# A change to a kernel

A Trainium2 kernel in Tile for eight cores. Each change is traced through the code before it is run; then its result is given, and at the end why.

## The inputs

From the reference program:

~~~python
kernel_name = 'mk_sandwich_d2_jaxref_r8_561d0c'
~~~

The reference program's inputs, by name, type and shape, before any split over the cores:

~~~text
L0_attn_x: bfloat16 [16, 512, 128]
L0_attn_q_w: bfloat16 [128, 128]
L0_attn_k_w: bfloat16 [128, 128]
L0_attn_v_w: bfloat16 [128, 128]
L0_attn_out_w: bfloat16 [128, 128]
L0_attn_out_b: bfloat16 [128]
L0_ffn_w1_w: bfloat16 [512, 128]
L0_ffn_w1_s: bfloat16 [512]
L0_ffn_w2_w: bfloat16 [512, 128]
L0_ffn_w2_s: bfloat16 [512]
L0_ffn_h1_w: bfloat16 [512, 512]
L0_ffn_h1_s: bfloat16 [512]
L0_ffn_h2_w: bfloat16 [512, 512]
L0_ffn_h2_s: bfloat16 [512]
L0_ffn_w3_w: bfloat16 [128, 512]
L0_ffn_w3_s: bfloat16 [128]
L1_attn_w_qkv: bfloat16 [128, 384]
L1_attn_w_out: bfloat16 [128, 128]
L1_ffn_gate_w: bfloat16 [8, 128]
L1_ffn_shared_gate: bfloat16 [256, 128]
L1_ffn_shared_up: bfloat16 [256, 128]
L1_ffn_shared_down: bfloat16 [128, 256]
L1_ffn_r_gate: bfloat16 [8, 256, 128]
L1_ffn_r_up: bfloat16 [8, 256, 128]
L1_ffn_r_down: bfloat16 [8, 128, 256]
~~~

## The kernel

This version passes the check below. Parts that the changes do not touch are left out, as marked.

~~~python
import numpy as np
from concourse import mybir
f16 = mybir.dt.float16
f32 = mybir.dt.float32
bf16 = mybir.dt.bfloat16
AF = mybir.ActivationFunctionType
ALU = mybir.AluOpType
AX = mybir.AxisListType
EPS = 1e-5
SCALE = 1.0 / np.sqrt(8.0)
def input_shard_spec():
    return {"L0_attn_x": (("core_a", "core_b", "hbm"), None, None)}
# ... lines 13 to 41 left out
def kernel(tc, ins, outs):
# ... lines 43 to 47 left out
    blob = np.concatenate(
        [ident_np, np.eye(128) - 1.0 / 128, triu, np.ones((128, 384)), K1, K2, V1, V2, Q1, Q2, T1, T2], axis=1
    ).astype(np.float16)
    cblob = nc.inline_tensor(blob, name="cblob")
    p = np.arange(128)
    small = np.zeros((128, 16), np.float32)
# ... lines 54 to 56 left out
    small[:, 4] = -0.5
    small[:, 8:16] = np.arange(8)[None, :]
    sblob = nc.inline_tensor(small, name="sblob")
    from contextlib import ExitStack
    with ExitStack() as es:
# ... lines 62 to 68 stand in the diff
        self.shape, self.dt, self.name, self.bufs, self.kind = shape, dt, name, bufs, kind
        self.t = None
        self.left = 0
# ... lines 72 to 84 stand in the diff
        o.alts = eng if isinstance(eng, list) else [(eng, cost)]
# ... lines 86 to 91 stand in the diff
                deps.add(self.lastw[k])
            o.ready = max(o.ready, self.avail.get(k, 0.0))
        for k in w:
            if k in self.lastw:
                deps.add(self.lastw[k])
            deps.update(self.readers.get(k, ()))
        for k in r:
            self.readers.setdefault(k, []).append(o)
        for k in w:
            self.lastw[k] = o
            self.readers[k] = []
        deps.discard(o)
        o.deps = deps
        o.nd = len(deps)
        for d in deps:
            d.users.append(o)
        lts = []
        for k in list(r) + list(w):
            lt = k if isinstance(k, LT) else (k[0] if isinstance(k, tuple) and isinstance(k[0], LT) else None)
            if lt is not None and lt.bufs is not None and lt not in lts:
                lts.append(lt)
        o.lts = lts
        for lt in lts:
            lt.left += 1
        self.ops.append(o)
        return o
def schedule(rec, alpha, stats=None):
    ops = rec.ops
# ... lines 120 to 126 stand in the diff
    live, alive = {}, set()
    free_at = {}
    pend = sorted([o for o in ops if nd[o.i] == 0], key=key)
    now = 0.0
    tfree = {}
# ... lines 132 to 134 left out
    order = []
    state = {"tbl": None, "lock": None}
    end = 0.0
    import heapq
    nleft = {}
    def can_alloc(o):
        need = {}
        tot = 0
        for lt in o.lts:
            if lt in alive:
                continue
            g = lt.kind if lt.kind else lt.name
            need[g] = need.get(g, 0) + 1
            cap = CAPS[lt.kind] if lt.kind else lt.bufs
            if live.get(g, 0) + need[g] > cap:
# ... lines 150 to 156 stand in the diff
    while n < len(ops):
        while releases and releases[0][0] <= now:
            _, _, lt = heapq.heappop(releases)
            live[lt.kind if lt.kind else lt.name] -= 1
        progress = False
        idle = {e for e in ("PE", "ACT", "DVE", "POOL", "SP") if tfree.get(e, 0.0) <= now}
        nxt = []
        for o in pend:
            if not idle:
                break
            es = [(e, c) for e, c in o.alts if e in idle]
            if not es:
                continue
# ... lines 170 to 176 stand in the diff
                continue
            if not can_alloc(o):
                continue
            for lt in o.lts:
                if lt not in alive:
# ... lines 182 to 184 left out
                    live[g] = live.get(g, 0) + 1
            if e == "ACT" and o.tbl and o.tbl != state["tbl"]:
                c = c + TBL
                state["tbl"] = o.tbl
            if o.lock:
                state["lock"] = o.lock[0] if o.lock[1] else None
            fin = now + c
# ... lines 192 to 194 left out
            end = max(end, done)
# ... lines 196 to 228 left out
        stats.update(end=end, busy=busy)
    return order
def record(K, chunks):
    R = Rec()
    op = R.op
    for name, (t,) in AVAIL.items():
        R.avail[K[name]] = t
    R.avail[(K["xb"], 0)] = 3000.0
    R.avail[(K["xb"], 1)] = 5200.0
    xb, x, xo, sm, ident = K["xb"], K["x"], K["xo"], K["sm"], K["idt"]
    chunk_of = {t: q for q, ts in enumerate(chunks) for t in ts}
    last_q = len(chunks) - 1
    def ident_ap():
        return K["idt"][:, 0:128]
    def Cm_ap():
# ... lines 244 to 275 stand in the diff
            for i in range(n):
                nc.tensor.transpose(pt[:, i, :], xns[i][:], ident_ap())
        op("PE", 120 * n, fnT, r=xns + [ident], w=[pt], chunk=q)
        def fnE(nc, e):
            if evac == "DVE":
                nc.vector.tensor_copy(out=dst(), in_=pt[:, 0:n, :])
            else:
                nc.scalar.copy(out=dst(), in_=pt[:, 0:n, :])
        op(evac, 60 + 107 * n, fnE, r=[pt], w=dkeys, chunk=q)
# ... lines 285 to 292 stand in the diff
                nc.vector.scalar_tensor_tensor(
                    out=(dst or x)[:, t, :], in0=y[:, i, :], scalar=rs[:, i:i + 1],
                    in1=(src or x)[:, t, :], op0=ALU.mult, op1=ALU.add)
            op("DVE", 265, fn, r=[(y, i), rs, skey(t) if skey else (x, t)], w=[((dst or x), t)], chunk=q)
    xnT, Qp, Kp, Va = K["xnT"], K["Qp"], K["Kp"], K["Va"]
    def l0_proj(b):
        tiles = list(range(4 * b, 4 * b + 4))
        q = chunk_of[4 * b]
        first = b == 0
        pre_ln_T(q, tiles, lambda: xnT[b][:].rearrange("p (n c) -> p n c", n=4), [xnT[b]], xb, lambda t: (xb, t // 4), first, "DVE" if first else "ACT")
        if first:
            for dn, sn in (("WkP", "kT"), ("WqP", "qT")):
                def fn(nc, e, dn=dn, sn=sn):
                    nc.vector.tensor_copy(out=K[dn][:, :, :, 0:16], in_=K[sn][:].rearrange("p o (s i c) -> p (o s) i c", s=2, i=4))
                op("DVE", 110, fn, r=[K[sn]], w=[K[dn]], chunk=q)
        for s in range(2):
            for wn, kind in (("WkP", "k"), ("WqP", "q")):
                ps = psm()
                def fn(nc, e, s=s, wn=wn, ps=ps):
                    nc.tensor.matmul(ps[:], lhsT=K[wn][:, s, :, :].rearrange("p i c -> p (i c)"), rhs=xnT[b][:], start=True, stop=True)
                op("PE", 430, fn, r=[K[wn], xnT[b]], w=[ps], chunk=q)
                if kind == "q":
                    def fn(nc, e, s=s, ps=ps):
                        (nc.vector.tensor_copy if first else nc.scalar.copy)(out=Qp[b][s][:], in_=ps[:])
                    op("DVE" if first else "ACT", 600 if first else 480, fn, r=[ps], w=[Qp[b][s]], chunk=q)
                else:
                    for a in range(2):
                        def fn(nc, e, s=s, a=a, ps=ps):
                            nc.scalar.activation(Kp[b][s][a][:], ps[:], AF.Identity, scale=sm[:, a:a + 1], bias=sm[:, 2 + a:3 + a])
                        op("ACT", 665, fn, r=[ps, sm], w=[Kp[b][s][a]], chunk=q)
        pv = psm()
        def fn(nc, e):
            for i in range(4):
                nc.tensor.matmul(pv[:, i * 128:(i + 1) * 128], lhsT=xnT[b][:, i * 128:(i + 1) * 128], rhs=K["vT"][:, 0, :], start=True, stop=True)
        op("PE", 450, fn, r=[xnT[b], K["vT"]], w=[pv], chunk=q)
        def fn(nc, e):
            nc.scalar.copy(out=Va[b][:, :, :, 0:8], in_=pv[:].rearrange("p (n h d) -> p n h d", n=4, d=8))
        op("ACT", 500, fn, r=[pv], w=[Va[b]], chunk=q)
    def heads(k):
        s, a = k // 4, (k // 2) % 2
        return [(s * 8 + i * 2 + a, s, a, i) for i in (2 * (k % 2), 2 * (k % 2) + 1)]
    def attention(t):
# ... lines 335 to 340 stand in the diff
            def fn(nc, e, hs_=hs_, pss=pss):
                for (h, s, a, i), pS in zip(hs_, pss):
# ... lines 343 to 353 stand in the diff
        mp = LT([128, 16], f32, "mp", bufs=2)
        m = LT([128, 16], f32, "m", bufs=2)
        df = LT([128, 16], f32, "df", bufs=3)
        mg = K["mneg"][t % 2]
        def fn(nc, e):
            nc.vector.tensor_reduce(out=mp[:], in_=bm[:, :, 0:7], axis=AX.X, op=ALU.max)
# ... lines 360 to 366 stand in the diff
            for s in range(2):
                nc.tensor.matmul(pq[:, s, :], lhsT=K["WqP"][:, s, :, :].rearrange("p i c -> p (i c)"), rhs=xnT[b][:, tl * 128:(tl + 1) * 128], start=True, stop=False)
                nc.tensor.matmul(pq[:, s, :], lhsT=mg[:, s, :, :].rearrange("p i c -> p (i c)"), rhs=ident_ap(), start=False, stop=True)
        op("PE", 450, fn, r=[mg, xnT[b], K["WqP"]], w=[pq], chunk=q)
        def fn(nc, e):
            nc.scalar.copy(out=Qa[:], in_=pq[:])
        op("ACT", 270, fn, r=[pq], w=[Qa], chunk=q)
        ef = LT([128, 16], f32, "ef", bufs=3)
        def fn(nc, e):
# ... lines 376 to 381 stand in the diff
            def fn(nc, e, hs_=hs_, pTs=pTs):
                for kt in range(4):
                    for j, (h, s, a, i) in enumerate(hs_):
# ... lines 385 to 391 stand in the diff
                def fn(nc, e, P=P, j=j, pTs=pTs):
                    nc.scalar.activation(P[:], pTs[j][:], AF.Exp, scale=float(SCALE))
                op("ACT", 480, fn, r=[pTs[j]], w=[P], chunk=q, tbl="exp")
                Ps.append(P)
            for j in range(2):
                h = hs_[j][0]
# ... lines 398 to 404 stand in the diff
        def fn(nc, e):
# ... lines 406 to 412 stand in the diff
        op("PE", 150, fn, r=[o], w=[pt], chunk=q)
        oTs = LT([128, 128], f16, "oTs", bufs=2)
        def fn(nc, e):
            nc.scalar.copy(out=oTs[:], in_=pt[:])
        op("ACT", 160, fn, r=[pt], w=[oTs], chunk=q)
        py = psm("M", (128, 1, 128))
# ... lines 419 to 425 stand in the diff
        def fn(nc, e):
            nc.vector.tensor_copy(out=scf[:], in_=sc[:])
            nc.vector.tensor_scalar(out=K["s1h"][:], in0=scf[:, 0:4], scalar1=0.5, scalar2=None, op0=ALU.mult)
            nc.vector.tensor_tensor(out=K["s12"][:], in0=K["s1h"][:], in1=scf[:, 4:8], op=ALU.mult)
            nc.vector.tensor_scalar(out=K["obm"][:], in0=Cm_ap(), scalar1=scf[:, 17:18], scalar2=None, op0=ALU.mult)
            nc.vector.tensor_scalar(out=K["cms"][:], in0=Cm_ap(), scalar1=scf[:, 16:17], scalar2=None, op0=ALU.mult)
        op("DVE", 800, fn, r=[sc, K["idt"]], w=[scf, K["s1h"], K["s12"], K["obm"], K["cms"]])
        def mm_copy(pcost, acost, mms, dst, rk, shape=(128, 512), dt=f32):
            ps = psm("M", shape, dt)
            def fn(nc, e):
                mms(nc, ps)
            op("PE", pcost, fn, r=rk, w=[ps])
            def fn2(nc, e):
                for d, s_ in dst(ps):
                    nc.scalar.copy(out=d, in_=s_)
            op("ACT", acost, fn2, r=[ps], w=wk_)
        wk_ = [K["oT"]]
        mm_copy(110, 160, lambda nc, p: nc.tensor.matmul(p[:], lhsT=K["ow"][:], rhs=Cm_ap(), start=True, stop=True), lambda p: [(K["oT"][:], p[:])], [K["ow"], K["idt"]], (128, 128))
# ... lines 444 to 446 left out
        wk_ = [K["w3sT"]]
        mm_copy(440, 480, f3, lambda p: [(K["w3sT"][:], p[:])], [K["w3n"], K["cms"]], (128, 4, 128))
        def fkv(nc, p):
            nc.tensor.matmul(p[:, 0:256], lhsT=K["qkvT"][:, 1, :], rhs=cb[:, 512:768], start=True, stop=True)
            nc.tensor.matmul(p[:, 256:512], lhsT=K["qkvT"][:, 2, :], rhs=cb[:, 768:1024], start=True, stop=True)
        wk_ = [K["Wkv"]]
        mm_copy(440, 480, fkv, lambda p: [(K["Wkv"][:], p[:])], [K["qkvT"], cb])
        wos = LT([128, 6], f32, "bnst", bufs=10)
        wom = LT([128, 2], f32, "wom", bufs=1)
        def fn(nc, e):
            nc.vector.bn_stats(out=wos[:], in_=K["wo"][:])
            nc.vector.bn_aggr(out=wom[:], in_=wos[:])
            nc.vector.tensor_scalar(out=K["woc"][:], in0=K["wo"][:], scalar1=wom[:, 0:1], scalar2=None, op0=ALU.subtract)
            nc.vector.tensor_copy(out=K["gwh"][:], in_=K["gw"][:])
        op("DVE", 700, fn, r=[K["wo"], K["gw"]], w=[wos, wom, K["woc"], K["gwh"]])
        def fq(nc, p):
            nc.tensor.matmul(p[:, 0:256], lhsT=K["qkvT"][:, 0, :], rhs=cb[:, 1024:1280], start=True, stop=True)
            nc.tensor.matmul(p[:, 256:384], lhsT=cb[:, 1280:1408], rhs=K["woc"][:], start=True, stop=True)
            nc.tensor.matmul(p[:, 384:512], lhsT=cb[:, 1408:1536], rhs=K["woc"][:], start=True, stop=True)
        wk_ = [K["Wq12"], K["M12"]]
        mm_copy(440, 560, fq, lambda p: [(K["Wq12"][:], p[:, 0:256]), (K["M12"][:], p[:, 256:512].rearrange("p (a b) -> p a b", a=2))], [K["qkvT"], cb, K["woc"]])
        wk_ = [K["gT"]]
        mm_copy(110, 110, lambda nc, p: nc.tensor.transpose(p[:], K["gwh"][:], K["idt"][0:8, 0:8]), lambda p: [(K["gT"][:], p[:])], [K["gwh"]], (128, 8), f16)
# ... lines 470 to 481 left out
    PEC = 0.62
    def ffn(q, tiles, fast):
        n = len(tiles)
        W = n * 128
        xT = LT([128, W], f16, "fxT%d" % n, bufs=3)
        pre_ln_T(q, tiles, lambda: xT[:].rearrange("p (n c) -> p n c", n=n), [xT], x, lambda t: (x, t), fast)
        h = LT([128, 4, W], f16, "fh%d" % n, bufs=5)
        for c in range(4):
            pab = psm("M", (128, 2, W))
            def fn(nc, e, c=c, pab=pab):
                nc.tensor.matmul(pab[:, 0, :], lhsT=K["w1T"][:, 0, c * 128:(c + 1) * 128], rhs=xT[:], start=True, stop=True)
                nc.tensor.matmul(pab[:, 1, :], lhsT=K["w2T"][:, 0, c * 128:(c + 1) * 128], rhs=xT[:], start=True, stop=True)
            op("PE", PEC * 2 * W, fn, r=[xT, K["w1T"], K["w2T"]], w=[pab], chunk=q)
            glu(q, W, pab, lambda h_=h, c=c: h_[:, c, :], (h, c), lambda c=c: K["s1h"][:, c:c + 1], lambda c=c: K["s12"][:, c:c + 1], fast, [K["s1h"], K["s12"]])
        for li, wn in enumerate(("h1T", "h2T")):
            h2 = LT([128, 4, W], f16, "fh%d" % n, bufs=5)
            pps = []
            for c2 in range(2):
                pp = psm("M", (128, 2, W))
                def fn(nc, e, c2=c2, pp=pp, h=h, wn=wn):
                    for j in range(2):
# ... lines 503 to 509 stand in the diff
                    for j in range(2):
                        c = 2 * c2 + j
                        nc.scalar.activation(h2[:, c, :], pps[c2][:, j, :], AF.Gelu, scale=K["scf"][:, 8 + 4 * li + c:9 + 4 * li + c])
            gc = 2 * (150 + 0.834 * W)
            if li == 0:
                op("ACT", 2 * gc, lambda nc, e, g=gelu: g(nc, (0, 1)), r=pps + [K["scf"]], w=[(h2, c) for c in range(4)], chunk=q, tbl="gelu", lock=(q, True), bias=GB)
            else:
                for c2 in range(2):
                    op("ACT", gc, lambda nc, e, g=gelu, c2=c2: g(nc, (c2,)), r=[pps[c2], K["scf"]], w=[(h2, 2 * c2), (h2, 2 * c2 + 1)], chunk=q, tbl="gelu", lock=(q, c2 == 0), bias=GB)
            h = h2
        py = psm("M", (128, n, 128))
        for i, t in enumerate(tiles):
            def fn(nc, e, i=i, h=h):
                for k in range(4):
                    nc.tensor.matmul(py[:, i, :], lhsT=h[:, k, i * 128:(i + 1) * 128], rhs=K["w3sT"][:, k, :], start=(k == 0), stop=(k == 3))
            op("PE", PEC * 512, fn, r=[(h, k) for k in range(4)] + [K["w3sT"]], w=[(py, i)], chunk=q)
        post_ln(q, tiles, py)
    def glu(q, W, P, dst, dkey, s_th, s_mul, fast, rk=()):
        th = LT([128, W], f32, "fth%d" % W, bufs=4)
        def fn(nc, e):
            nc.scalar.activation(th[:], P[:, 0, :], AF.Tanh, scale=s_th())
# ... lines 531 to 533 left out
        else:
            bs = LT([128, W], f16, "bs%d" % W, bufs=4)
            g = LT([128, W], f16, "fgh%d" % W, bufs=4)
            def fn(nc, e):
                nc.scalar.mul(bs[:], P[:, 1, :], s_mul())
            op("ACT", 55 + (90 if rk else 0) + 0.834 * W, fn, r=[P] + list(rk), w=[bs], chunk=q)
        def fn(nc, e):
            nc.vector.scalar_tensor_tensor(out=g[:], in0=th[:], scalar=1.0, in1=P[:, 0, :], op0=ALU.add, op1=ALU.mult)
        op("DVE", 70 + 1.042 * W, fn, r=[th, P], w=[g], chunk=q)
        if fast:
            def fn(nc, e):
                nc.vector.scalar_tensor_tensor(out=dst(), in0=P[:, 1, :], scalar=s_mul(), in1=g[:], op0=ALU.mult, op1=ALU.mult)
# ... lines 546 to 553 stand in the diff
        W = n * 128
        b = tiles[0] // 4
        xT = LT([128, W], f16, "fxT%d" % n, bufs=3)
        pre_ln_T(q, tiles, lambda: xT[:].rearrange("p (n c) -> p n c", n=n), [xT], x, lambda t: (x, t), fast)
        for i, t in enumerate(tiles):
            pk = psm()
            def fn(nc, e, i=i, pk=pk):
                nc.tensor.matmul(pk[:], lhsT=xT[:, i * 128:(i + 1) * 128], rhs=K["Wkv"][:], start=True, stop=True)
            op("PE", PEC * 512, fn, r=[xT, K["Wkv"]], w=[pk], chunk=q)
            vv = LT([128, 256], f32, "vv", bufs=3)
            def fn(nc, e, pk=pk, vv=vv):
                nc.scalar.copy(out=vv[:], in_=pk[:, 256:512])
            op("ACT", 270, fn, r=[pk], w=[vv], chunk=q)
            kv = LT([128, 256], f16, "kv", bufs=8)
            def fn(nc, e, pk=pk, vv=vv, kv=kv):
                nc.vector.tensor_tensor(out=kv[:], in0=pk[:, 0:256], in1=vv[:], op=ALU.mult)
# ... lines 570 to 572 left out
        order = [tiles[0]] + list(range(4 * b, tiles[0])) + tiles[1:]
        seq = [(t, j) for t in order for j in range(2)]
        def fn(nc, e):
            U = K["cb"][:, 0:512]
            for qq, (t, j) in enumerate(seq):
                kv = kvs[t][:, j * 128:(j + 1) * 128]
                last = qq == len(seq) - 1
                if t < tiles[0]:
                    nc.tensor.matmul(pc[:], lhsT=kv, rhs=U[:, 128:128 + W], start=False, stop=last)
                else:
                    lo = (t - tiles[0]) * 128
                    nc.tensor.matmul(pc[:, lo:W], lhsT=kv, rhs=U[:, 0:W - lo], start=(qq == 0), stop=last)
        op("PE", PEC * W * len(seq), fn, r=[kvs[t] for t in order] + [K["cb"]], w=[pc], chunk=q)
        Cs = LT([128, W], f32, "C%d" % n, bufs=2)
        def fn(nc, e):
            nc.scalar.copy(out=Cs[:], in_=pc[:])
# ... lines 589 to 591 left out
        def fn(nc, e):
            for j in range(2):
                nc.tensor.matmul(pq[:, j, :], lhsT=K["Wq12"][:, j * 128:(j + 1) * 128], rhs=xT[:], start=True, stop=True)
        op("PE", PEC * 2 * W, fn, r=[xT, K["Wq12"]], w=[pq], chunk=q)
        def fn(nc, e):
            nc.vector.tensor_tensor(out=P12[:], in0=pq[:], in1=Cs[:].unsqueeze(1).to_broadcast([128, 2, W]), op=ALU.mult)
        op("DVE", 70 + 2.084 * W, fn, r=[pq, Cs], w=[P12], chunk=q)
        py = psm("M", (128, n, 128))
        for i, t in enumerate(tiles):
            def fn(nc, e, i=i):
                for j in range(2):
                    nc.tensor.matmul(py[:, i, :], lhsT=P12[:, j, i * 128:(i + 1) * 128], rhs=K["M12"][:, j, :], start=(j == 0), stop=(j == 1))
            op("PE", PEC * 256, fn, r=[P12, K["M12"]], w=[(py, i)], chunk=q)
        post_ln(q, tiles, py)
    def moe(q, tiles, fast):
        n = len(tiles)
        W = n * 128
        xT = LT([128, W], f16, "mxT%d" % n, bufs=2)
        pre_ln_T(q, tiles, lambda: xT[:].rearrange("p (n c) -> p n c", n=n), [xT], x, lambda t: (x, t), fast)
        pl = psm("M", (128, n, 8))
# ... lines 612 to 618 stand in the diff
        ixf = LT([128, n], f32, "ixf%d" % n, bufs=2)
        sg = LT([128, n], f32, "sg%d" % n, bufs=2)
        oh16 = LT([128, n, 16], f16, "oh16%d" % n, bufs=2)
        def fn(nc, e):
# ... lines 623 to 629 stand in the diff
        def fn(nc, e):
# ... lines 631 to 644 stand in the diff
                nc.tensor.transpose(pw[:, i, :], oh16[:, i, :], ident_ap())
        op("PE", 150 * n, fn, r=[oh16], w=[pw], chunk=q)
        wTs = LT([16, n, 128], f16, "wTs%d" % n, bufs=2)
# ... lines 648 to 661 stand in the diff
            P = psm("M", (128, 2, W))
            def fn(nc, e, half=half, P=P):
                for j, wn in enumerate(("sgT", "suT")):
                    nc.tensor.matmul(P[:, j, :], lhsT=K[wn][:, 0, half * 128:(half + 1) * 128], rhs=xT[:], start=True, stop=True)
            op("PE", PEC * 2 * W, fn, r=[xT, K["sgT"], K["suT"]], w=[P], chunk=q, bias=-3000.0)
            glu(q, W, P, lambda half=half: hT[:, half, :], (hT, half), half_, half_, fast)
        xe = LT([128, 8, W], f16, "xe%d" % n, bufs=2)
# ... lines 669 to 676 stand in the diff
            for j, wn in enumerate(("rgT", "ruT")):
                for g4 in range(2):
                    def fn(nc, e, half=half, P=P, j=j, wn=wn, g4=g4):
                        for e_ in range(4 * g4, 4 * g4 + 4):
                            nc.tensor.matmul(P[:, j, :], lhsT=K[wn][:, 0, e_ * 256 + half * 128:e_ * 256 + half * 128 + 128], rhs=xe[:, e_, :], start=(e_ == 0), stop=(e_ == 7))
                    op("PE", PEC * 4 * W, fn, r=[(xe, g4), K[wn]], w=[P], chunk=q)
# ... lines 683 to 691 stand in the diff
                ts_ = slice(i * 128, (i + 1) * 128)
                for half in range(2):
                    nc.tensor.matmul(py[:, i, :], lhsT=hT[:, half, ts_], rhs=K["sdT"][:, half, :], start=(half == 0), stop=False)
                for half in range(2):
                    for e_ in range(8):
# ... lines 697 to 718 stand in the diff
    "qkvT": (16000.0,), "sgT": (17200.0,), "suT": (18400.0,), "rgT": (20500.0,), "ruT": (22600.0,), "wo": (24500.0,),
    "gw": (24700.0,), "sdn": (25000.0,), "rdn": (26500.0,),
}
def const_tiles(mk):
    K = {}
    for name, shape, dt in [
        ("xb", [128, 8, 128], bf16), ("cb", [128, 1536], f16), ("idt", [128, 256], f16), ("sm", [128, 16], f32),
# ... lines 726 to 730 left out
        ("x", [128, 8, 128], f32), ("xo", [128, 8, 128], bf16), ("WqP", [128, 2, 4, 32], f16), ("WkP", [128, 2, 4, 32], f16),
# ... lines 732 to 736 left out
        K[name] = mk(shape, dt, name)
    K["mneg"] = [mk([128, 2, 4, 32], f16, f"mneg{i}") for i in range(2)]
    K["xnT"] = [mk([128, 512], f16, f"xnT{b}") for b in range(2)]
    K["Qp"] = [[mk([128, 512], f16, f"Qp{b}{s}") for s in range(2)] for b in range(2)]
    K["Kp"] = [[[mk([128, 512], f16, f"Kp{b}{s}{a}") for a in range(2)] for s in range(2)] for b in range(2)]
    K["Va"] = [mk([128, 4, 16, 9], f16, f"Va{b}") for b in range(2)]
    return K
def _body(tc, nc, ins, out, cblob, sblob, es):
    cst = es.enter_context(tc.sbuf_pool(name="cst", bufs=1))
    wk = es.enter_context(tc.sbuf_pool(name="wk", bufs=2))
    psP = es.enter_context(tc.psum_pool(name="psP", bufs=PSTOT))
    psV = es.enter_context(tc.psum_pool(name="psV", bufs=1))
    es.enter_context(tc.manual_schedule())
    def mk(shape, dt, name):
        lt = LT(shape, dt, name)
        lt.t = cst.tile(shape, dt, name=name)
# ... lines 753 to 758 stand in the diff
    nc.sync.dma_start(out=K["xb"][:, 0:4, :], in_=x_in[:, 0:4, :])
    nc.scalar.dma_start(out=K["idt"][:], in_=cblob[:, 0:256])
    nc.scalar.dma_start(out=K["sm"][:], in_=sblob[:, :])
    wT("kT", "L0_attn_k_w")
# ... lines 763 to 766 left out
    nc.scalar.dma_start(out=K["cb"][:], in_=cblob[:, 256:])
    nc.scalar.dma_start(out=K["w3n"][:], in_=ins["L0_ffn_w3_w"][:, :])
    for i, k in enumerate(["L0_ffn_w1_s", "L0_ffn_w2_s", "L0_ffn_h1_s", "L0_ffn_h2_s"]):
# ... lines 770 to 790 left out
    for v in K["Va"]:
        nc.vector.memset(v[:], 0.0)
        nc.vector.memset(v[64:128, 3, :, 8:9], 1.0)
    R = record(K, CHUNKS)
    order = schedule(R, ALPHA)
    engs = {"PE": nc.tensor, "ACT": nc.scalar, "DVE": nc.vector, "POOL": nc.gpsimd, "SP": nc.sync}
    for o, e in order:
        for lt in o.lts:
            if lt.t is None:
                if lt.kind == "V":
                    lt.t = psV.tile(lt.shape, lt.dt, name="pO")
                elif lt.kind:
                    lt.t = psP.tile(lt.shape, lt.dt, name="ps")
# ... lines 804 to 816 stand in the diff
~~~

## The check

Each version is built for the chip and then run in the instruction-level simulator with its race detector on. The run must end, and the outputs must be finite and agree with the reference within bounds. A version can fail by a data race, a semaphore race, a deadlock, NaN or inf, wrong values, a read of memory that it has not written, or a refusal by the build. The simulator fills memory that was never written with NaN and refuses most reads of bytes that still belong to an earlier tile. Tile gives a tile its slot at its first write; tiles of one tag take their slots in the order in which the code first writes them, while other ready work may be reordered; a deadlock over slots is found when the kernel is built. The race detector takes semaphore waits and drains, with what follows from them, as order. Queue order serves between TensorE's matmuls and transposes, except in the row-tile case below; on another engine it does not order a compute instruction's write after an earlier compute instruction's read, whatever the distance. It also counts as data races, when nothing orders them, two engines on one PSUM bank and 32-partition quadrant, reads included; two matmuls from different row tiles of one tiling mode into one bank and quadrant; and two Pool instructions in which different Q7 cores both read or both write the same 16 partitions, the cores being counted from each operand's start partition. A wait on an engine's compute instruction covers its earlier compute instructions. Most reads of SBUF or PSUM bytes last written under another tensor's name are refused, padding included.

## Change 1, to the kernel above

~~~diff
--- before.py
+++ after.py
@@ -62,7 +62,7 @@
         _body(tc, nc, ins, out, cblob, sblob, es)
 LAT = 90.0
 TBL = 1290.0
-CAPS = {"S": 3, "T": 4, "M": 4, "V": 1}
+CAPS = {"S": 4, "T": 4, "M": 4, "V": 1}
 PSTOT = 7
 class LT:
     def __init__(self, shape, dt, name, bufs=None, kind=None):
@@ -72,13 +72,14 @@
     def __getitem__(self, i):
         return self.t[i]
 class Op:
-    __slots__ = ("i", "alts", "fn", "deps", "users", "lts", "lat", "tbl", "lock", "chunk", "cp", "ready", "nd", "end", "bias")
+    __slots__ = ("i", "alts", "fn", "deps", "users", "lts", "lat", "tbl", "lock", "chunk", "cp", "ready", "nd", "end", "bias", "stage", "islock")
 class Rec:
     def __init__(self):
         self.ops = []
         self.lastw = {}
         self.readers = {}
         self.avail = {}
+        self.stage = "proj"
     def op(self, eng, cost, fn, r=(), w=(), lat=0.0, tbl=None, lock=None, chunk=0, bias=0.0):
         o = Op()
         o.i = len(self.ops)
@@ -86,6 +87,8 @@
         o.fn, o.lat, o.tbl, o.lock, o.chunk, o.bias = fn, lat, tbl, lock, chunk, bias
         o.users = []
         o.ready = 0.0
+        o.islock = bias > 0.0
+        o.stage = self.stage
         deps = set()
         for k in r:
             if k in self.lastw:
@@ -120,7 +123,7 @@
     for o in reversed(ops):
         c = min(c for _, c in o.alts) + o.lat
         o.cp = c + max((u.cp + LAT for u in o.users), default=0.0)
-    key = lambda o: (-(o.cp - alpha * o.chunk + o.bias), o.i)
+    key = lambda o: (-(o.cp - alpha * o.chunk + o.bias + BIAS.get(o.stage, 0.0)), o.i)
     nd = [len(o.deps) for o in ops]
     ready = [o.ready for o in ops]
     left = {}
@@ -150,7 +153,8 @@
                 return False
             if lt.kind in ("S", "T", "M"):
                 tot += 1
-        if tot and sum(live.get(k, 0) for k in "STM") + tot > PSTOT:
+        lim = PSTOT - (2 if state["lock"] is not None and not o.lock and not o.islock else 0)
+        if tot and sum(live.get(k, 0) for k in "STM") + tot > lim:
             return False
         return True
     n = 0
@@ -170,7 +174,7 @@
             if ready[o.i] > now:
                 nxt.append(ready[o.i])
                 continue
-            e, c = es[0]
+            e, c = min(es, key=lambda t: t[1])
             if e == "ACT" and state["lock"] is not None and o.tbl == "exp":
                 continue
             if e == "ACT" and o.tbl == "gelu" and state["lock"] is not None and o.lock[0] != state["lock"]:
@@ -244,32 +248,42 @@
         return K["idt"][:, 128:256]
     def psm(kind="M", shape=(128, 512), dt=f32):
         return LT(list(shape), dt, "ps", bufs=PSTOT, kind=kind)
-    def stats_op(nc_, q, src, keys, mv, i):
-        st = LT([128, 6], f32, "bnst", bufs=10)
-        def fn(nc, e):
-            nc.vector.bn_stats(out=st[:], in_=src())
-            nc.vector.bn_aggr(out=mv[:, i, :], in_=st[:])
-        op("DVE", 335, fn, r=keys, w=[(mv, i), st], chunk=q)
+    def stats_op(q, srcs, keys, mv, zero_mean=False):
+        sts = [LT([128, 6], f32, "bnst", bufs=16) for _ in srcs]
+        junk = LT([128, 128], bf16, "junk", bufs=2)
+        def fn(nc, e):
+            if e is nc.scalar:
+                for i, s_ in enumerate(srcs):
+                    nc.scalar.activation(junk[:], s_(), AF.Square, scale=RS128, accum_out=mv[:, i, 1:2])
+                return
+            for st, s_ in zip(sts, srcs):
+                nc.vector.bn_stats(out=st[:], in_=s_())
+            for i, st in enumerate(sts):
+                nc.vector.bn_aggr(out=mv[:, i, :], in_=st[:])
+        n = len(srcs)
+        alts = [("DVE", 402 if n == 1 else 280 * n + 60)]
+        if zero_mean and q in ACTST:
+            alts.append(("ACT", 270 * n))
+        op(alts, 0, fn, r=keys, w=[(mv, i) for i in range(n)] + sts + [junk], chunk=q)
     def rstd_op(q, mv, n):
         ve = LT([128, 4], f32, "ve", bufs=8)
         rs = LT([128, 4], f32, "rs", bufs=12)
         def fn(nc, e):
             nc.gpsimd.tensor_tensor(out=ve[:, 0:n], in0=mv[:, 0:n, 1:2].rearrange("p n o -> p (n o)"), in1=K["epsT"][:].to_broadcast([128, n]), op=ALU.add)
             nc.gpsimd.tensor_tensor(out=rs[:, 0:n], in0=ve[:, 0:n], in1=sm[:, 4:5].to_broadcast([128, n]), op=ALU.pow)
-        op("POOL", 560 + 160 * n, fn, r=[(mv, i) for i in range(n)] + [sm], w=[rs, ve], chunk=q)
+        op("POOL", 595 + 160 * n, fn, r=[(mv, i) for i in range(n)] + [sm], w=[rs, ve], chunk=q)
         return rs
     def pre_ln_T(q, tiles, dst, dkeys, src, skey, fast, evac="ACT"):
         n = len(tiles)
         mv = LT([128, 4, 2], f32, "mv", bufs=12)
-        for i, t in enumerate(tiles):
-            stats_op(None, q, lambda t=t: src[:, t, :], [skey(t)], mv, i)
+        stats_op(q, [lambda t=t: src[:, t, :] for t in tiles], [skey(t) for t in tiles], mv)
         rs = rstd_op(q, mv, n)
         xns = []
         for i, t in enumerate(tiles):
             xn = LT([128, 128], f16, "xn", bufs=10)
             def fn(nc, e, i=i, t=t, xn=xn):
                 e.tensor_scalar(out=xn[:], in0=src[:, t, :], scalar1=mv[:, i, 0:1], scalar2=rs[:, i:i + 1], op0=ALU.subtract, op1=ALU.mult)
-            op([("DVE", 230)] if fast else [("POOL", 770)], 0, fn, r=[skey(t), (mv, i), rs], w=[xn], chunk=q)
+            op(LNA[q], 0, fn, r=[skey(t), (mv, i), rs], w=[xn], chunk=q)
             xns.append(xn)
         pt = psm("M", (128, 4, 128), f16)
         def fnT(nc, e):
@@ -285,8 +299,7 @@
     def post_ln(q, tiles, y, dst=None, src=None, skey=None):
         n = len(tiles)
         mv = LT([128, 4, 2], f32, "mv", bufs=12)
-        for i in range(n):
-            stats_op(None, q, lambda i=i: y[:, i, :], [(y, i)], mv, i)
+        stats_op(q, [lambda i=i: y[:, i, :] for i in range(n)], [(y, i) for i in range(n)], mv, True)
         rs = rstd_op(q, mv, n)
         for i, t in enumerate(tiles):
             def fn(nc, e, i=i, t=t):
@@ -335,6 +348,7 @@
         q = chunk_of[t]
         b, tl = t // 4, t % 4
         bm = LT([128, 16, 8], f32, "bm", bufs=3)
+        R.stage = ("max", t)
         for k in range(8):
             pss = [psm("S") for _ in range(2)]
             hs_ = heads(k)
@@ -343,11 +357,8 @@
                     r = slice(32 * i, 32 * i + 16)
                     nc.tensor.matmul(pS[:], lhsT=Qp[b][s][r, tl * 128:(tl + 1) * 128], rhs=Kp[b][s][a][r, :], start=True, stop=True)
             (h0, s, a, _) = hs_[0]
+            op("PE", 470, fn, r=[Qp[b][s], Kp[b][s][a]], w=pss + [("order", "S")], chunk=q)
             for j, ((h, s, a, i), pS) in enumerate(zip(hs_, pss)):
-                def fn(nc, e, h=h, s=s, a=a, i=i, pS=pS):
-                    r = slice(32 * i, 32 * i + 16)
-                    nc.tensor.matmul(pS[:], lhsT=Qp[b][s][r, tl * 128:(tl + 1) * 128], rhs=Kp[b][s][a][r, :], start=True, stop=True)
-                op("PE", 360, fn, r=[Qp[b][s], Kp[b][s][a]], w=[pS], chunk=q)
                 def fn(nc, e, h=h, pS=pS):
                     nc.vector.tensor_reduce(out=bm[:, h, :], in_=pS[:].rearrange("p (k c) -> p k c", c=64), axis=AX.X, op=ALU.max)
                 op("DVE", 602, fn, r=[pS], w=[(bm, h)], chunk=q)
@@ -360,7 +371,7 @@
             nc.vector.tensor_tensor(out=m[:], in0=mp[:], in1=bm[:, :, 7], op=ALU.max)
             nc.vector.tensor_scalar(out=mg[:, :, :, 16:18], in0=m[:].rearrange("p (s i a) -> p s i a", s=2, i=4), scalar1=-1.0, scalar2=None, op0=ALU.mult)
             nc.vector.tensor_tensor(out=df[:], in0=mp[:], in1=m[:], op=ALU.subtract)
-        op("DVE", 590, fn, r=[(bm, h) for h in range(16)], w=[mp, m, df, mg], chunk=q)
+        op("DVE", 690, fn, r=[(bm, h) for h in range(16)], w=[mp, m, df, mg], chunk=q)
         Qa = LT([128, 2, 128], f16, "Qa", bufs=3)
         pq = psm("M", (128, 2, 128))
         def fn(nc, e):
@@ -376,6 +387,7 @@
             nc.scalar.activation(ef[:], df[:], AF.Exp, scale=float(SCALE))
         op("ACT", 110, fn, r=[df], w=[ef], chunk=q, tbl="exp")
         pO = LT([128, 16, 9], f32, "pO", bufs=1, kind="V")
+        R.stage = ("exp", t)
         for k in range(8):
             hs_ = heads(k)
             pTs = [psm("T", (128, 4, 128)) for _ in hs_]
@@ -385,7 +397,7 @@
                         r = slice(32 * i, 32 * i + 18)
                         nc.tensor.matmul(pTs[j][:, kt, :], lhsT=Kp[b][s][a][r, 128 * kt:128 * kt + 128], rhs=Qa[r, s, :], start=True, stop=True)
             s, a = k // 4, (k // 2) % 2
-            op("PE", 560, fn, r=[Qa, Kp[b][s][a]], w=pTs, chunk=q)
+            op("PE", 500, fn, r=[Qa, Kp[b][s][a]], w=pTs + [("order", "T")], chunk=q)
             Ps = []
             for j in range(2):
                 P = LT([128, 4, 128], f16, "P", bufs=8)
@@ -398,7 +410,8 @@
                 def fn(nc, e, j=j, h=h, Ps=Ps):
                     for kt in range(4):
                         nc.tensor.matmul(pO[:, h, :], lhsT=Ps[j][:, kt, :], rhs=Va[b][:, kt, h, :], start=(kt == 0), stop=(kt == 3))
-                op("PE", 170, fn, r=[Ps[j], Va[b]], w=[(pO, h)], chunk=q)
+                op("PE", 110, fn, r=[Ps[j], Va[b]], w=[(pO, h)], chunk=q)
+        R.stage = ("fin", t)
         l = LT([128, 16], f32, "l", bufs=2)
         rl = LT([128, 16], f32, "rl", bufs=2)
         o = LT([128, 16, 8], f16, "o", bufs=2)
@@ -406,7 +419,7 @@
             nc.vector.scalar_tensor_tensor(out=l[:], in0=ef[:], scalar=1.0, in1=pO[:, :, 8], op0=ALU.add, op1=ALU.mult)
             nc.vector.reciprocal(out=rl[:], in_=l[:])
             nc.vector.tensor_tensor(out=o[:], in0=pO[:, :, 0:8], in1=rl[:].unsqueeze(2).to_broadcast([128, 16, 8]), op=ALU.mult)
-        op("DVE", 570, fn, r=[ef] + [(pO, h) for h in range(16)], w=[l, rl, o], chunk=q)
+        op("DVE", 710, fn, r=[ef] + [(pO, h) for h in range(16)], w=[l, rl, o], chunk=q)
         pt = psm("M", (128, 128), f16)
         def fn(nc, e):
             nc.tensor.transpose(pt[:], o[:].rearrange("p h d -> p (h d)"), ident_ap())
@@ -419,7 +432,7 @@
         def fn(nc, e):
             nc.tensor.matmul(py[:, 0, :], lhsT=oTs[:], rhs=K["oT"][:], start=True, stop=False)
             nc.tensor.matmul(py[:, 0, :], lhsT=K["cb"][:, 128:256], rhs=K["obm"][:], start=False, stop=True)
-        op("PE", 230, fn, r=[oTs, K["oT"], K["obm"], K["cb"]], w=[(py, 0)], chunk=q)
+        op("PE", 300, fn, r=[oTs, K["oT"], K["obm"], K["cb"]], w=[(py, 0)], chunk=q)
         post_ln(q, [t], py, src=xb, skey=lambda t: (xb, t // 4))
     def prep():
         sc, scf, cb = K["sc"], K["scf"], K["cb"]
@@ -503,7 +516,7 @@
                         c = 2 * c2 + j
                         for k in range(4):
                             nc.tensor.matmul(pp[:, j, :], lhsT=K[wn][:, k, c * 128:(c + 1) * 128], rhs=h[:, k, :], start=(k == 0), stop=(k == 3))
-                op("PE", PEC * 8 * W, fn, r=[(h, k) for k in range(4)] + [K[wn]], w=[pp], chunk=q, bias=GB if li else 0.0)
+                op("PE", 0.78 * 8 * W, fn, r=[(h, k) for k in range(4)] + [K[wn]], w=[pp], chunk=q, bias=GB if li else 0.0)
                 pps.append(pp)
             def gelu(nc, c2s, pps=pps, h2=h2, li=li):
                 for c2 in c2s:
@@ -546,8 +559,8 @@
             op("DVE", 130 + 1.042 * W, fn, r=[P, g] + list(rk), w=[dkey], chunk=q)
         else:
             def fn(nc, e):
-                nc.gpsimd.tensor_tensor(out=dst(), in0=bs[:], in1=g[:], op=ALU.mult)
-            op("POOL", 90 + 2.0 * W, fn, r=[bs, g], w=[dkey], chunk=q)
+                e.tensor_tensor(out=dst(), in0=bs[:], in1=g[:], op=ALU.mult)
+            op([("POOL", 110 + 2.03 * W), ("DVE", 70 + 0.525 * W)], 0, fn, r=[bs, g], w=[dkey], chunk=q)
     kvs = {}
     def l1(q, tiles, fast):
         n = len(tiles)
@@ -612,7 +625,7 @@
         def fn(nc, e):
             for i in range(n):
                 nc.tensor.matmul(pl[:, i, :], lhsT=xT[:, i * 128:(i + 1) * 128], rhs=K["gT"][:], start=True, stop=True)
-        op("PE", 150, fn, r=[xT, K["gT"]], w=[pl], chunk=q)
+        op("PE", 60, fn, r=[xT, K["gT"]], w=[pl], chunk=q)
         lg = LT([128, n, 8], f32, "lg%d" % n, bufs=2)
         mx = LT([128, n, 8], f32, "mx%d" % n, bufs=2)
         ix = LT([128, n, 8], mybir.dt.uint32, "ix%d" % n, bufs=2)
@@ -623,7 +636,7 @@
             nc.vector.tensor_copy(out=lg[:], in_=pl[:])
             for i in range(n):
                 nc.vector.max(out=mx[:, i, :], in_=lg[:, i, :])
-        op("DVE", 150 + 90 * n, fn, r=[pl], w=[lg, mx], chunk=q)
+        op("DVE", 180 + 90 * n, fn, r=[pl], w=[lg, mx], chunk=q)
         def fn(nc, e):
             nc.scalar.activation(sg[:], mx[:, :, 0], AF.Tanh, scale=0.5)
         op("ACT", 110, fn, r=[mx], w=[sg], chunk=q)
@@ -631,14 +644,14 @@
             for i in range(n):
                 nc.vector.max_index(out=ix[:, i, :], in_max=mx[:, i, :], in_values=lg[:, i, :])
             nc.vector.tensor_copy(out=ixf[:], in_=ix[:, :, 0])
-        op("DVE", 120 + 90 * n, fn, r=[mx, lg], w=[ix, ixf], chunk=q)
+        op("DVE", 170 + 90 * n, fn, r=[mx, lg], w=[ix, ixf], chunk=q)
         def fn(nc, e):
             nc.vector.tensor_scalar(out=sg[:], in0=sg[:], scalar1=0.5, scalar2=0.5, op0=ALU.mult, op1=ALU.add)
             for i in range(n):
                 nc.vector.tensor_scalar(out=oh16[:, i, 0:8], in0=sm[:, 8:16], scalar1=ixf[:, i:i + 1], scalar2=None, op0=ALU.is_equal)
             for i in range(n):
                 nc.vector.tensor_scalar(out=oh16[:, i, 8:16], in0=sm[:, 8:16], scalar1=ixf[:, i:i + 1], scalar2=sg[:, i:i + 1], op0=ALU.is_equal, op1=ALU.mult)
-        op("DVE", 120 + 270 * n, fn, r=[sg, ixf, sm], w=[sg, oh16], chunk=q)
+        op("DVE", 160 + 300 * n, fn, r=[sg, ixf, sm], w=[sg, oh16], chunk=q)
         pw = psm("M", (16, n, 128), f16)
         def fn(nc, e):
             for i in range(n):
@@ -648,14 +661,15 @@
         def fn(nc, e):
             nc.scalar.copy(out=wTs[:], in_=pw[:])
         op("ACT", 60 + 0.834 * W, fn, r=[pw], w=[wTs], chunk=q)
-        bc = LT([128, 16, W], f16, "bc%d" % n, bufs=2)
+        bc = LT([128, 2, 8, W], f16, "bc%d" % n, bufs=2)
         dk = ("scr", q)
         def fn(nc, e):
             nc.sync.dma_start(out=K["wdr"][q][0:16, :], in_=wTs[:].rearrange("p n c -> p (n c)"))
         op("SP", 60, fn, r=[wTs], w=[dk], lat=2100, chunk=q)
-        def fn(nc, e):
-            nc.sync.dma_start(out=bc[:], in_=K["wdr"][q][0:16, :].partition_broadcast(128))
-        op("SP", 60, fn, r=[dk], w=[bc], lat=5000, chunk=q)
+        for z in (1, 0):
+            def fn(nc, e, z=z):
+                nc.sync.dma_start(out=bc[:, z, :, :], in_=K["wdr"][q][8 * z:8 * z + 8, :].partition_broadcast(128))
+            op("SP", 60, fn, r=[dk], w=[(bc, z)], lat=3700 if z else 5200, chunk=q)
         hT = LT([128, 4, W], f16, "mh%d" % n, bufs=2)
         half_ = lambda: 0.5
         for half in range(2):
@@ -669,8 +683,8 @@
         for g4 in range(2):
             def fn(nc, e, g4=g4):
                 s_ = slice(4 * g4, 4 * g4 + 4)
-                nc.vector.tensor_tensor(out=xe[:, s_, :], in0=xT[:].unsqueeze(1).to_broadcast([128, 4, W]), in1=bc[:, 8 + 4 * g4:12 + 4 * g4, :], op=ALU.mult)
-            op("DVE", 70 + 0.525 * 4 * W, fn, r=[xT, bc], w=[(xe, g4)], chunk=q)
+                nc.vector.tensor_tensor(out=xe[:, s_, :], in0=xT[:].unsqueeze(1).to_broadcast([128, 4, W]), in1=bc[:, 1, s_, :], op=ALU.mult)
+            op("DVE", 70 + 0.525 * 4 * W, fn, r=[xT, (bc, 1)], w=[(xe, g4)], chunk=q)
         he = LT([128, 2, 8, W], f16, "he%d" % n, bufs=2)
         for half in range(2):
             P = psm("M", (128, 2, W))
@@ -683,9 +697,12 @@
             glu(q, W, P, lambda half=half: hT[:, 2 + half, :], (hT, 2 + half), half_, half_, fast)
             for e0 in range(0, 8, 4 if fast else 2):
                 ne = 4 if fast else 2
+                alts = [("DVE", 70 + 0.525 * ne * W)]
+                if not fast:
+                    alts.append(("POOL", 70 + 2.03 * ne * W))
                 def fn(nc, e, half=half, e0=e0, ne=ne):
-                    (nc.vector if fast else nc.gpsimd).tensor_tensor(out=he[:, half, e0:e0 + ne, :], in0=hT[:, 2 + half, :].unsqueeze(1).to_broadcast([128, ne, W]), in1=bc[:, e0:e0 + ne, :], op=ALU.mult)
-                op("DVE" if fast else "POOL", 70 + (0.525 if fast else 2.03) * ne * W, fn, r=[(hT, 2 + half), bc], w=[(he, half, e) for e in range(e0, e0 + ne)], chunk=q)
+                    e.tensor_tensor(out=he[:, half, e0:e0 + ne, :], in0=hT[:, 2 + half, :].unsqueeze(1).to_broadcast([128, ne, W]), in1=bc[:, 0, e0:e0 + ne, :], op=ALU.mult)
+                op(alts, 0, fn, r=[(hT, 2 + half), (bc, 0)], w=[(he, half, e) for e in range(e0, e0 + ne)], chunk=q)
         py = psm("M", (128, n, 128))
         for i, t in enumerate(tiles):
             def fn(nc, e, i=i):
@@ -697,22 +714,47 @@
                         nc.tensor.matmul(py[:, i, :], lhsT=he[:, half, e_, ts_], rhs=K["rdT"][:, half, e_, :], start=False, stop=(half == 1 and e_ == 7))
             op("PE", PEC * 18 * 128, fn, r=[(hT, 0), (hT, 1), K["sdT"]] + [(he, hf, e_) for hf in range(2) for e_ in range(8)] + [(K["rdT"], c, qq) for c in range(2) for qq in range(2)], w=[(py, i)], chunk=q)
         post_ln(q, tiles, py, dst=xo)
+    def send(q, tiles):
+        n = len(tiles)
+        lo = tiles[0]
+        def fn(nc, e):
+            cc = K["cc"]()
+            cc.remote_dma_broadcast_einops(K["ev"][q][:], xo[:, lo:lo + n, :].rearrange("p t d -> p (t d)"), remote_sem=cc.sems[q], repeat="R p f -> S p R f")
+            cc.wait_inc(cc.sems[q], 16, acquire=[K["ev"][q][:]])
+        op("POOL", 400, fn, r=[(xo, t) for t in tiles], w=[("arrived", q)], lat=4500, chunk=q)
+        for z in range(2):
+            def fn(nc, e, z=z):
+                for i in range(n):
+                    nc.sync.dma_start(out=K["o_v"][:, 4 * z:4 * z + 4, lo + i, :], in_=K["ev"][q][:, 4 * z:4 * z + 4, i * 128:(i + 1) * 128])
+            op("SP", 400 * n, fn, r=[("arrived", q)], w=[("stored", q, z)], lat=3500, chunk=q)
     l0_proj(0)
+    R.stage = "prep"
     prep()
+    R.stage = "proj1"
     l0_proj(1)
     for q, tiles in enumerate(chunks):
         for t in tiles:
             attention(t)
     for q, tiles in enumerate(chunks):
         fast = q in FAST
+        R.stage = ("ffn", q)
         ffn(q, tiles, fast)
+        R.stage = ("l1", q)
         l1(q, tiles, fast)
+        R.stage = ("moe", q)
         moe(q, tiles, fast)
+        R.stage = ("send", q)
+        send(q, tiles)
     return R
 GB = 20000.0
+BIAS = {}
 ALPHA = 3000.0
 CHUNKS = [[0, 1], [2, 3], [4, 5], [6, 7]]
 FAST = {3}
+ACTST = {0, 1, 2, 3}
+RS128 = float(1.0 / np.sqrt(128.0))
+LN_ANY = [("POOL", 770), ("DVE", 230)]
+LNA = [LN_ANY, LN_ANY, LN_ANY, LN_ANY]
 AVAIL = {
     "kT": (4100.0,), "qT": (5600.0,), "vT": (6500.0,), "idt": (3800.0,), "sm": (4800.0,), "ow": (6000.0,), "cb": (7500.0,),
     "w3n": (8000.0,), "sc": (9500.0,), "w1T": (9500.0,), "w2T": (10500.0,), "h1T": (12700.0,), "h2T": (14800.0,),
@@ -753,6 +795,16 @@
         return lt
     K = const_tiles(mk)
     K["wdr"] = [nc.dram_tensor(f"scr{i}", [16, 128 * len(ts)], f16) for i, ts in enumerate(CHUNKS)]
+    K["ev"] = [cst.tile([128, 8, 128 * len(ts)], bf16, name=f"ev{q}") for q, ts in enumerate(CHUNKS)]
+    K["o_v"] = out[:, :, :].flatten_outer_dims().rearrange("(r t p) d -> p r t d", r=8, p=128)
+    K["ccs"] = []
+    def get_cc():
+        if not K["ccs"]:
+            c = tc.collective(replica_groups=[list(range(8))], shared_outs=[e_[:] for e_ in K["ev"]], sems=len(CHUNKS))
+            K["cch"] = c.__enter__()
+            K["ccs"].append(c)
+        return K["cch"]
+    K["cc"] = get_cc
     x_in = ins["L0_attn_x"][:, :, :].flatten_outer_dims().rearrange("(t p) d -> p t d", p=128)
     def wT(name, key, view=None):
         nc.sync.dma_start_transpose(out=K[name][:], in_=view if view is not None else ins[key][:, :])
@@ -804,13 +856,5 @@
                 else:
                     lt.t = wk.tile(lt.shape, lt.dt, name=lt.name, bufs=lt.bufs)
         o.fn(nc, engs[e])
-    xo = K["xo"]
-    every = cst.tile([128, 8, 1024], bf16, name="every")
-    with tc.collective(replica_groups=[list(range(8))], shared_outs=[every[:]], sems=1) as cc:
-        (recv,) = cc.sems
-        cc.remote_dma_broadcast_einops(every[:], xo[:].rearrange("p t d -> p (t d)"), remote_sem=recv, repeat="R p f -> S p R f")
-        cc.wait_inc(recv, 16, acquire=[every[:]])
-    o_v = out[:, :, :].flatten_outer_dims().rearrange("(r t p) d -> p r t d", r=8, p=128)
-    for r in range(8):
-        eng = nc.sync if r % 2 == 0 else nc.scalar
-        eng.dma_start(out=o_v[:, r, :, :], in_=every[:, r, :].rearrange("p (t d) -> p t d", d=128))
+    for c in K["ccs"]:
+        c.__exit__(None, None, None)
~~~

### Trace

1. The hunks in order.
 - `CAPS["S"]` goes from 3 to 4; `PSTOT` stays 7 (tag "ps", pool psP).
 - `Op` and `Rec` gain `stage` and `islock`; the key adds `BIAS.get(...)`.
 - `can_alloc` gets `lim`; the engine choice becomes the cheapest idle one.
 - `stats_op` takes a list of sources, bnst bufs becomes 16, a "junk" tag appears, and there is an ACT form with `accum_out`.
 - `pre_ln_T` normalises on POOL or DVE through `LNA[q]`.
 - Attention merges two score matmuls into one op and adds `("order", ...)` keys; costs change.
 - `glu` and the `he` product may run on either POOL or DVE.
 - `bc` becomes [128, 2, 8, W], loaded by two DMAs.
 - `send` replaces the final exchange: four `ev` tiles, four collective semaphores, and stores per chunk.

2. Scheduler fields. `stage` and `islock` are in `__slots__`, and both are set in `op`. `BIAS` is `{}`, so every lookup gives 0.0; stages are strings or tuples and hash. `("order", "S")` in a write list reaches `isinstance(k[0], LT)`, which is false for a string, so `lt` is None and no tile is counted. It only chains the PE ops.

3. Can S = 4 overfill PSUM? The total test still bounds S+T+M by `lim`, at most 7. V has its own pool of one, so at most 8 banks are in use. One [128,512] f32 tile is 2048 B, one bank. The merged op needs two S tiles at once, and a cap of 4 allows two pairs.

4. Can `lim` stall the scheduler? With a lock held, plain ops see 5. Take T = 4 with exp blocked by the lock, and the holder's first-layer pair in M = 2, so 6 are live. The gelu itself allocates no PSUM. When it ends, 4 are live, plain ops may take one more, and the two second-layer `pp` tiles carry `bias=GB`, so `islock` is true and they see 7: 5 + 2 = 7 fits. The M cap of 4 is unchanged, and plain ops become more restricted than before. The new rule leaves room for the holder.

5. Merged score matmuls. For k = 0 the heads have i = 0 and 1, so rows 0:16 and 32:48; for k = 3, i = 2 and 3, rows 64:80 and 96:112; k = 7 repeats that with s = 1, a = 1. These are different row tiles. Do they share a bank? Each writes its own `psm("S")` tile, one bank each, so the two do not share one. `s` and `a` for the dependency list come from `hs_[0]`, and both heads of a pair share them. Removing the per-head PE op leaves each `pS` written once, and the reduce reads the `pss` item it depends on.

6. `stats_op` on DVE. For n = 4, four bn_stats fill four `sts`, then four bn_aggr fill `mv[:, i, :]`. Each tile in `sts` is separate. `wos` still says `"bnst", bufs=10` while the others say 16. Does that break? The scheduler admits `wos` only at ten or fewer live, the stricter count. How the pool treats two bufs values for one name is not on the printed lines, so it stays an open risk.

7. `stats_op` on ACT. `Square` with `scale=RS128` gives x²/128, and its row sum is the mean square, placed in `mv[:, i, 1:2]`, f32. Is `mv[:, i, 0:1]` then NaN and read? `rstd_op` reads only `mv[:, 0:n, 1:2]`, and `post_ln` uses only `rs`. `pre_ln_T` does read column 0, but its call leaves `zero_mean` False, so only DVE is offered there. Column 0 is never read unwritten.

8. Is the mean square equal to the variance? `post_ln` computes `y * rs + src` with no mean subtraction, so y has to be centred already for the earlier version to be right. The printed weights agree: `oT`, `obm` and `w3sT` go through `Cm` or `cms`, and `M12` uses `woc`. The MoE preparation of `sdT` and `rdT` is left out, but its product goes through the same formula. Values agree to f16 rounding.

9. Operands of that ACTIVATE. Input is PSUM f32 [128,128], output `junk` bf16 in SBUF, accumulator f32 in SBUF. The Trainium skill's ScalarE activation tables page says the accumulator output adds the fp32 results along the free dim, so bf16 applies only to the discarded output. A `junk` tile on the DVE path, or `sts` on the ACT path, is requested and never written; a slot comes at the first write, so such a tile takes none.

10. Growth in SBUF: `junk` 2 × 256 B and six small bnst tiles. `ev` is 4 × 8 × 256 × 2 = 16384 B, against `every` at 8 × 1024 × 2 = 16384 B. The full total cannot be formed.

11. Engine alternatives. The `xn` op reads `x` or `xb`, `mv`, `rs`: all SBUF. In `glu` the product reads `bs` and `g`, SBUF tiles. `he` reads `hT` and `bc`, SBUF. So POOL never meets PSUM, and `e` is the chosen engine in each. `LNA` has four entries; q runs 0..3, and `l0_proj` uses q = 0 and 2.

12. `bc` halves. `oh16[:, i, 0:8]` is the plain mask, 8:16 the gated one. For z = 1 rows 8:16 go to `bc[:, 1]`; for z = 0 rows 0:8 go to `bc[:, 0]`. W = 256: source and destination are both [128, 8, 256]. `xe` read rows 8+4·g4 before and reads `bc[:, 1, s_, :]` now, the same rows. `he` keeps rows 0:8 through `bc[:, 0, ...]`. Keys `(bc, 1)` and `(bc, 0)` match the DMA that writes each.

13. `send`. For q = 0, `xo[:, 0:2, :]` flattens to [128, 256]; `ev[0]` is [128, 8, 256], matching `p R f`. For q = 3, lo = 6, tiles 6:8. The op reads `(xo, t)` for both tiles, the keys `post_ln` writes. Stores for z = 0, 1 and i = 0, 1 put [128, 4, 128] into `o_v[:, 4z:4z+4, lo+i, :]`: 4 × 2 × 2 = 16 DMAs cover 8 ranks × 8 tiles once each.

14. Can a wait on one chunk take another's increments? Each chunk has its own `cc.sems[q]`, with `sems=len(CHUNKS)` = 4, and each waits once for 16. The earlier exchange also waited 16 for one broadcast with the same einops form; the count did not depend on the payload width, which is what differs here. No semaphore is reused.

15. Can the blocking wait deadlock eight cores? Each core issues its chunk q send before waiting on q, and all run one program in one order. The send of q needs local work and earlier waits, so by induction from q = 0 every wait is likely met. The stores depend on `("arrived", q)`, and `acquire=[K["ev"][q][:]]` ties the arriving bytes to the later SP reads.

16. Early entry of the collective. `get_cc` enters once at the first `send`, naming all four `ev`, and exit follows the last op. Each `ev` is used for nothing else, so an early peer write hits no live data. Do weight transposes overlap remote writes? The Trainium skill's hang page warns of that. MoE for chunk 0 consumes `sgT`, `rgT` and others before the first send, and Tile serialises transposes against remote sends.

17. Weighing. No certain fault was found. The open points are two bufs values under "bnst" (step 6), unwritten tiles (step 9), and ordinary ops inside an open collective (step 16); all concern builder behaviour. The riskiest new access is the SP read of `ev[q]`, closed by `cc.wait_inc(cc.sems[q], 16, acquire=[K["ev"][q][:]])`. The forecast is a pass.

Verdict before the run: it passes the check (chance of passing: 73 in 100).

### Result

The version was refused by the build.

~~~text
AssertionError: In a pool, same tags must have the same bufs, align_bytes and offset, but bufs 10 != 16 or align_bytes 32 != 32 or offset None != None for bnst
~~~

## Trying a fix

Step 6 left this open: `wos` in `prep` still asks for `"bnst", bufs=10`, while the new `stats_op` asks for `bufs=16`. Those are the message's 10 and 16; align_bytes 32 and offset None agree on both sides. The pool `wk` refuses one tag with two bufs values, so `wos` must ask for 16.

~~~diff
--- before.py
+++ after.py
@@ -465,5 +465,5 @@
         wk_ = [K["Wkv"]]
         mm_copy(440, 480, fkv, lambda p: [(K["Wkv"][:], p[:])], [K["qkvT"], cb])
-        wos = LT([128, 6], f32, "bnst", bufs=10)
+        wos = LT([128, 6], f32, "bnst", bufs=16)
         wom = LT([128, 2], f32, "wom", bufs=1)
         def fn(nc, e):
~~~

With `wos` at 16, every printed request for "bnst" names one count, and the scheduler's cap matches the pool's. No slot is added beyond the 16 of the change. What remains is what the refusal may have hidden: unwritten `junk` or `sts` tiles whose engine was not chosen, the SBUF total, the ACT form of the statistics, and four sends inside one open collective. These leave a moderate risk. Chance of passing: 66 in 100.

The patched version passed the check.

The pass confirms the cause: with `wos` at 16 the build accepts the tag, and no second fault shows in the check; nothing was run on a chip. The patch cures the fault. It takes back no line of the change and adds no dependency. The only effect in the kernel's own scheduler is that `can_alloc` now admits `wos` up to sixteen live, itself included. No other printed "bnst" request needs mending.

## Why change 1 failed

The rule comes from the message itself: within one pool, requests under one tag must agree in `bufs`, `align_bytes` and `offset`; here only `bufs` differs. The name serves as the tag here, since `wk.tile(lt.shape, lt.dt, name=lt.name, bufs=lt.bufs)` passes no other. Before the change the two places that request "bnst" agreed, and that agreement protected them. Order is no protection: both ops are always scheduled, so the second count to reach the pool trips the assertion.

On a chip. The build refuses this version, so no program exists and nothing reaches a chip.

The trace in hindsight. Step 6 found the exact pair and asked the right question, then left it as "an open risk", saying that the pool's treatment "is not on the printed lines". Step 17 filed it under builder behaviour and forecast a pass. Slots are shared per tag, so two counts for one tag contradict each other about one set of slots. Both ops are unconditional, which made this outrank the other open points, and the patched version passed with those left as they were. The remark that the scheduler admits `wos` at ten or fewer live is true only with `wos` itself counted, since `live.get(g, 0) + need[g] > cap` refuses it once ten others are live; it concerns the kernel's own bookkeeping, not the pool.

Step 15 treats the wait as blocking. By default `cc.wait_inc` executes nothing and holds no engine; this core's later accesses of the acquired `ev[q]` wait. The deadlock argument therefore rested on a wrong premise, though its conclusion stands.

To carry over. When a change alters `bufs` for a tag (here the tile name serves as the tag), search for every other request under that tag in the same pool and compare the counts; one left at the old number is refused by the build.
